# A change to a kernel

A Trainium2 kernel in raw Bass. Each change is traced through the code before it is run; then its result is given, and at the end why.

## The inputs

From the reference program:

~~~python
kernel_name = 'mk_metaformer_d1_conv_nchw512_r4_ecfa96'
~~~

The reference program's inputs, by name, type and shape:

~~~text
x: float32 [4, 128, 16, 16]
L0_conv_norm_g: float32 [128]
L0_conv_norm_b: float32 [128]
L0_conv_in_proj_w: float32 [128, 32]
L0_conv_conv_w: float32 [64, 4]
L0_conv_conv_b: float32 [64]
L0_conv_x_proj_w: float32 [34, 64]
L0_conv_dt_proj_w: float32 [64, 2]
L0_conv_dt_proj_b: float32 [64]
L0_conv_A_log: float32 [64, 16]
L0_conv_D_param: float32 [64]
L0_conv_out_proj_w: float32 [32, 64]
L0_conv_proj_w: float32 [128, 128]
L0_conv_proj_b: float32 [128]
L0_conv_skip_scale: float32 [1]
L0_ffn_router_w: float32 [16, 128]
L0_ffn_gate_w: float32 [16, 128, 256]
L0_ffn_up_w: float32 [16, 128, 256]
L0_ffn_down_w: float32 [16, 256, 128]
~~~

## The kernel

This version passes the check below. Parts that the changes do not touch are left out, as marked.

~~~python
from contextlib import ExitStack
import numpy as np
import concourse.bass as bass
from concourse import mybir
P = 128
BATCH, C, T = 4, 128, 256
CHUNKS, DM, DI = 4, 32, 64
PAIRS = CHUNKS // 2
NS = 16
RANK = 2
TAPS = 4
E, F = 16, 256
FH = F // P
N = PAIRS * T
BLK = T // P
LN2 = float(np.log(2.0))
EPS_IN, EPS = 1e-6, 1e-5
LOG1P_SCALE = 0.28174741
QUAD1 = (1.267423225, 1.1272176987)
QUAD2 = (-0.77120759, 2.0020381392)
ROOT = float(np.sqrt(LOG1P_SCALE))
STEPS = BATCH * NS
FIRST = 28
ITEMS = BATCH * E
BESIDE = STEPS - FIRST
LAG = 2
BY_PE = 2 * NS
BC_RING = 6
G_RING = 4
U_RING = HC_RING = 4
H_RING = 3
LAST_C2 = FIRST - 2
BESIDE_STEPS = {"DVE": {1: "gated", 4: "norm", 6: "tokens", 7: "top", 8: "mix"},
                "PE": {1: "out", 2: "var", 4: "centre", 5: "var_t", 7: "logits", 8: "turn", 9: "x1"},
                "ACT": {1: "sq", 2: "rstd", 4: "sq_t", 5: "rstd_t", 7: "exp", 8: "gates", 9: "x1", 10: "spread"}}
BESIDE_ITEMS = {"DVE": {0: "gated", 3: "norm", 6: "tokens", 7: "top", 8: "mix"},
                "PE": {0: "total", 1: "out", 2: "var", 4: "centre", 5: "var_t", 7: "logits", 9: "turn", 10: "x1",
                       11: "skip_D"},
                "ACT": {1: "sq", 2: "rstd", 4: "sq_t", 5: "rstd_t", 8: "exp", 9: "gates", 10: "x1"}}
BESIDE_TAIL = {"DVE": {0: "gated", 2: "norm", 4: "tokens", 5: "top", 6: "mix"},
               "PE": {0: "total", 1: "out", 2: "var", 3: "centre", 4: "var_t", 5: "logits", 7: "turn", 8: "x1"},
               "ACT": {1: "sq", 2: "rstd", 3: "sq_t", 4: "rstd_t", 6: "exp", 7: "gates", 8: "x1", 9: "spread"}}
F32, F32R, U32 = mybir.dt.float32, mybir.dt.float32r, mybir.dt.uint32
ALU, ACT = mybir.AluOpType, mybir.ActivationFunctionType
COLS = {}
_at = 0
for _name, _width in (("norm_g", 1), ("norm_b", 1), ("proj_b", 1), ("skip", 1), ("conv_w", TAPS), ("conv_b", 1),
                      ("D", 1), ("dt_b", 1), ("A_log", NS), ("in_x", P), ("in_z", P), ("bc", P), ("dt_in", P),
# ... lines 49 to 51 left out
NPACK = _at
def build(nc, x, params, gate_w, up_w, down_w, out):
    with ExitStack() as ctx:
        def sb(name, shape, dt=F32):
            return ctx.enter_context(nc.sbuf_tensor(name, shape, dt))
        bank = [ctx.enter_context(nc.psum_tensor(f"bank{i}", [P, N], F32)) for i in range(8)]
        R, H = 4, 7
        STATE_SUM = (5, 6, 6, 6)
        def da_bank(k):
            return k % 2 if k < FIRST else 0
        def c_bank(k):
            return (2, 3)[k % 2] if k < LAST_C2 else 3
        def gate_bank(n):
            return (2, 1)[n % 2]
        def up_bank(n):
            return 5 if n < BESIDE else (5, 0)[n % 2]
        def sum_bank(b):
            return 3 if b < BATCH - 1 else 7
        def before(bank_of, k):
            return max((j + 1 for j in range(k) if bank_of(j) == bank_of(k)), default=0)
        X = sb("X", [P, BATCH, T])
# ... lines 73 to 78 left out
        ident = sb("ident", [P, P])
        M = sb("M", [P, P])
        wprep = sb("wprep", [P, 3, P])
        skip_w = sb("skip_w", [P, P])
        proj_w = sb("proj_w", [P, P])
        centred_w = sb("centred_w", [P, P])
        D_w = sb("D_w", [P, P])
        bias = sb("bias", [P, 1])
        bias_c = sb("bias_c", [P, 1])
        shift = sb("shift", [P, 1])
        iota_e = sb("iota_e", [P, BLK, E])
        A = sb("A", [P, NS])
        unit = sb("unit", [P, 2 * NS])
        xm = sb("xm", [P, BATCH, T])
        sq = sb("sq", [P, BATCH, T])
        chk = sb("chk", [P, BATCH, T])
        xc = sb("xc", [P, BATCH, N])
# ... lines 96 to 98 left out
        L = sb("L", [P, BLK, E])
        top = sb("top", [P, BLK, 8])
# ... lines 101 to 105 left out
        CE = sb("CE", [E, BATCH, T])
        Gs = sb("Gs", [P, G_RING, N])
        xs = sb("xs", [P, 2, N])
# ... lines 109 to 111 left out
        hc = sb("hc", [P, HC_RING, N])
# ... lines 113 to 116 left out
        with ExitStack() as rows_ctx:
            BC_rows = rows_ctx.enter_context(nc.sbuf_tensor("BC_rows", [4 * NS, BATCH, N], F32))
        C_rows = sb("C_rows", [P, BATCH, N], F32R)
        BC_far = nc.dram_tensor("BC_far", (BATCH, 4 * NS, N), F32, kind="Internal").ap()
        CE_far = nc.dram_tensor("CE_far", (BATCH, E // 2, N), F32, kind="Internal").ap()
        var_in_w = xc[:, 0, 0:P]
        part = sq[:, 0:2, :].rearrange("p b t -> p (b t)")
        tn = xm
# ... lines 125 to 128 left out
        def half(buf, i):
            return buf[:, 2 * i:2 * i + 2, :].rearrange("p b t -> p (b t)")
        eps_in, eps, zero, rest_row, quad1, quad2 = (cst[:, i:i + 1] for i in range(6))
        def p(name):
            a, b = COLS[name]
            return par[:, a:b]
        names = ("x_in0 x_in1 par_in wg_in wu_in wd_in mean_c const0 const1 ident0 ident_r M_r D_w_r rest0 unit0 unit1 sel_r "
                 "A_r prep_r prepd_r skipw_r projw_r bias_r bias_p bias_c_r da0 shift_r "
                 "cen_r sq_r var_r ln_r rstd_r norm_r chk_r xi_r z_r tap0_r conv_r xc_r zs_r dtraw_r bc_r brow_r brow_a bch_r bcl_r pC "
                 "abs_r relu_r lz_r lw_r s1_r s2_r t1_r t2_r dt_r dtx_r "
                 "dA_r u_r scan_r hc_r red_r acc_r tot_r y_r "
                 "op_r bsq_r bvar_r bln_r brstd_r y3_r x1p_r x1_r tc_r tsq_r tvar_r tln_r trstd_r tn_r "
                 "lg_r L_r top_r topi_r topf_r ex_r sum_r w0_r w1_r eq_r ow_r ce_r tr_r ceh_r "
                 "xs_r g_r up_r th_r m_r hid_r yd_r res_r out_d "
                 ).split() \
            + [f"far{b}" for b in range(BATCH)] + [f"BC_in{i}" for i in range(BC_RING)] \
            + [f"ce_far{b}" for b in range(BATCH)] + [f"Gs_in{i}" for i in range(G_RING)]
        S = {n: ctx.enter_context(nc.semaphore(n)) for n in names}
        def by_pe(k):
            return k < BY_PE or k % NS == NS - 1
        def red_count(k):
            return sum(1 for i in range(k) if by_pe(i))
        def acc_count(k):
            return sum(1 for i in range(BY_PE, k) if not by_pe(i) and i % NS)
        def step_at(slot):
            return FIRST + slot
        def soft_turn(k):
            g, o = divmod(k - 1, 5)
            return (g + 1, o) if 0 <= g and g + 1 < BATCH else (None, None)
        def chain(engine, k):
            b, o = divmod(k, NS)
            if b - 1 not in range(BATCH):
                return None, None
            table = (BESIDE_STEPS if b == 1 else BESIDE_TAIL if b == BATCH else BESIDE_ITEMS)[engine]
            return table.get(o), b - 1
        block = ctx.enter_context(nc.Block())
        @block.sync
        def _(sp):
            for i in range(2):
                sp.dma_start(X[:, 2 * i:2 * i + 2, :], x[2 * i:2 * i + 2].rearrange("b c t -> c b t"))\
                    .then_inc(S[f"x_in{i}"], 16)
            sp.dma_start(Wg[:], gate_w.rearrange("e h f -> h e f")).then_inc(S["wg_in"], 16)
            sp.dma_start(Wu[:], up_w.rearrange("e h f -> h e f")).then_inc(S["wu_in"], 16)
            sp.dma_start(Wd[:], down_w.rearrange("e (f p) h -> p e f h", p=P)).then_inc(S["wd_in"], 16)
            def spread_bc(k):
                b, s = divmod(k, NS)
                if s == 0:
                    sp.wait_ge(S[f"far{b}"], 16)
                old = k - BC_RING
                if old >= 0:
                    sp.wait_ge(S["u_r" if old < FIRST else "hc_r"], old + 1)
                width = N if k < FIRST else 2 * N
                row = BC_far[b].rearrange("(j s w) n -> j s (w n)", w=2, j=2)[:, s:s + 1]
                for j in range(2):
                    sp.dma_start(BCs[DI * j:DI * (j + 1), k % BC_RING].rearrange("p w n -> p (w n)")[:, 0:width],
                                 row[j, :, 0:width].broadcast_to([DI, width])).then_inc(S[f"BC_in{k % BC_RING}"], 16)
            def put_rows(b):
                if b < 2:
                    sp.wait_ge(S["brow_r"], b + 1)
                else:
                    sp.wait_ge(S["brow_a"], BATCH - b)
                sp.dma_start(BC_far[b], BC_rows[:, b, :]).then_inc(S[f"far{b}"], 16)
            def put_result(b):
                sp.wait_ge(S["res_r"], b + 1)
                sp.dma_start(out[b], X[:, b, :]).then_inc(S["out_d"], 16)
            put_rows(0)
            for k in range(BC_RING):
                spread_bc(k)
            put_rows(1)
            for k in range(BC_RING, STEPS):
                spread_bc(k)
                if k in (NS // 2, NS // 2 + 1):
                    put_rows(k - NS // 2 + 2)
                if k - FIRST == E + 7:
                    put_result(0)
            for b in range(1, BATCH):
                put_result(b)
            sp.wait_ge(S["out_d"], 16 * BATCH)
        @block.gpsimd
        def _(pool):
# ... lines 209 to 215 left out
            pool.wait_ge(S["mean_c"], 1)
            g.tensor_tensor(M[:], ident[:], mean_w[:], ALU.subtract).then_inc(S["M_r"], 1)
            g.memset(var_in_w, (1.0 + EPS) / C).then_inc(S["const0"], 1)
            for i, value in enumerate((EPS_IN * EPS, EPS, 0.0, 0.0, ROOT * QUAD1[0], QUAD2[0])):
                g.memset(cst[:, i:i + 1], value).then_inc(S["const0"], 1)
            for row in (32, 96):
                pool.wait_ge(S["const0"], 7)
                if row > 32:
                    pool.wait_ge(S["rest0"], 1)
                g.memset(cst[row:row + 32, 3:4], -1.0).then_inc(S["rest0"], 1)
            pool.wait_ge(S["rest0"], 2)
            g.memset(unit[:], 0.0).then_inc(S["unit0"], 1)
            pool.wait_ge(S["unit0"], 1)
            for q in range(4):
                v = unit[32 * q:32 * q + 32, :]
                g.affine_select(out=v, in_=v, compare_op=ALU.not_equal, fill=1.0, base=0,
                                pattern=[[-1, 32]], channel_multiplier=1).then_inc(S["unit1"], 1)
            pool.wait_ge(S["unit1"], 4)
            g.iota(iota_e[:], pattern=[[0, BLK], [1, E]], base=0, channel_multiplier=0,
                   allow_small_or_imprecise_dtypes=True).then_inc(S["const1"], 1)
            pool.wait_ge(S["par_in"], 16)
            g.tensor_scalar(D_w[:], ident[:], p("D"), None, ALU.mult).then_inc(S["D_w_r"], 1)
            def scan_source(b):
                pool.wait_ge(S["dt_r"], b + 1)
                g.tensor_tensor(dtx[:, b, :], dt[:, b, :], xc[:, b, :], ALU.mult).then_inc(S["dtx_r"], 1)
            def add_relu(b):
                pool.wait_ge(S["t2_r"], b + 1)
                g.tensor_tensor(dt[:, b, :], dt[:, b, :], y[:, b, :], ALU.add).then_inc(S["dt_r"], 1)
            def scan_input(k):
                if k % NS == 0:
                    pool.wait_ge(S["dtx_r"], k // NS + 1)
                pool.wait_ge(S[f"BC_in{k % BC_RING}"], 32 * (k // BC_RING + 1))
                if k >= U_RING:
                    pool.wait_ge(S["scan_r"], k - U_RING + 1)
                g.tensor_tensor(u[:, k % U_RING], dtx[:, k // NS, :], BCs[:, k % BC_RING, 0], ALU.mult)\
                    .then_inc(S["u_r"], 1)
            def add_state(k):
                if BY_PE <= k < STEPS and not by_pe(k) and k % NS:
                    pool.wait_ge(S["hc_r"], k + 1)
                    pool.wait_ge(S["acc_r"], acc_count(k))
                    g.tensor_tensor(y[:, k // NS, :], y[:, k // NS, :], hc[:, k % HC_RING], ALU.add).then_inc(S["acc_r"], 1)
            def scale_tokens(pr):
                b = 2 * pr // E
                pool.wait_ge(S[f"Gs_in{pr % G_RING}"], 16 * (pr // G_RING + 1))
                if pr >= 2:
                    pool.wait_ge(S["up_r"], 2 * (pr - 1))
                g.tensor_tensor(xs[:, pr % 2, :].rearrange("p (e t) -> p e t", t=T),
                                tn[:, b:b + 1, :].broadcast_to([P, 2, T]),
                                Gs[:, pr % G_RING, :].rearrange("p (e t) -> p e t", t=T), ALU.mult).then_inc(S["xs_r"], 1)
            scan_source(0)
            scan_input(0)
            scan_input(1)
            for k in range(FIRST):
                scan_input(k + 2)
                gr, o = soft_turn(k - 2)
                if o == 3:
                    add_relu(gr)
                if o == 4:
                    scan_source(gr)
            scale_tokens(0)
            for n in range(ITEMS):
                k = step_at(n)
                if k + 2 < STEPS:
                    scan_input(k + 2)
                add_state(k - 1)
                if n % 2 == 0 and n + 2 < ITEMS and (n + 2) % E:
# ... lines 282 to 285 left out
        def _(act):
            a = nc.scalar
            act.dma_start(par[:], params).then_inc(S["par_in"], 16)
            a.preload_act_table_set("natural_log_exp_and_others")
            act.wait_ge(S["par_in"], 16)
            act.wait_ge(S["const0"], 7)
            a.activation(A[:], p("A_log"), ACT.Exp, bias=zero).then_inc(S["A_r"], 1)
            for i in range(2):
# ... lines 294 to 301 left out
            def gate_z(b):
                act.wait_ge(S["z_r"], 4 * (b // 2) + 3 + b % 2)
                a.activation(zs[:, b, :], bank[b][:], ACT.Silu, bias=zero).then_inc(S["zs_r"], 1)
            def present_tap(b):
                act.wait_ge(S["xi_r"], 4 * (b // 2) + 3 + b % 2)
                cw = COLS["conv_w"][0] + TAPS - 1
                a.activation(y[:, b, :], bank[4 + b][:], ACT.Copy, scale=par[:, cw:cw + 1]).then_inc(S["tap0_r"], 1)
            def convolved(b):
                i, j = divmod(b, 2)
                act.wait_ge(S["conv_r"], (TAPS - 1) * 2 * i + (TAPS - 2) * 2 + j + 1)
                a.activation(xc[:, b, :], y[:, b, :], ACT.Silu, bias=p("conv_b")).then_inc(S["xc_r"], 1)
            def round_c(b):
                act.wait_ge(S["bc_r"], b + 1)
                a.activation(C_rows[64:128, b, :], bank[b][64:128, :], ACT.Copy).then_inc(S["bch_r"], 1)
            def bc_rows(b):
                act.wait_ge(S["bc_r"], b + 1)
                a.activation(BC_rows[:, b, :], bank[b][0:4 * NS, :], ACT.Copy).then_inc(S["brow_a"], 1)
            def softplus_z(b):
                act.wait_ge(S["abs_r"], b + 1)
                act.wait_ge(S["shift_r"], 1)
                a.activation(dt[:, b, :], dt[:, b, :], ACT.Sigmoid, scale=-1.0, bias=shift[:]).then_inc(S["lz_r"], 1)
            def square_z(b):
                act.wait_ge(S["lz_r"], b + 1)
                a.activation(dtx[:, b, :], dt[:, b, :], ACT.Square, bias=zero).then_inc(S["lw_r"], 1)
# ... lines 326 to 331 left out
            def quadratic_2(b):
                if b == 0:
                    act.wait_ge(S["abs_r"], 2)
                else:
                    act.wait_ge(S["t1_r"], b + 1)
                a.activation(bank[R + 1 if b == 0 else R][:], dtx[:, b, :], ACT.Square, bias=quad2)\
                    .then_inc(S["s2_r"], 1)
# ... lines 339 to 359 left out
            def decay(k):
                if k % NS == 0:
                    act.wait_ge(S["dt_r"], k // NS + 1)
                if before(da_bank, k):
                    act.wait_ge(S["scan_r"], before(da_bank, k))
                s = k % NS
                rows = [v.rearrange("p (q t) -> p q t", t=T)[:, :, 1:T] for v in (bank[da_bank(k)][:], dt[:, k // NS, :])]
                a.activation(rows[0], rows[1], ACT.Exp, scale=A[:, s:s + 1], bias=zero).then_inc(S["dA_r"], 1)
            a.preload_act_table_set("natural_log_exp_and_others")
            act.wait_ge(S["A_r"], 2)
            act.wait_ge(S["da0"], 2)
            for k in range(2):
                decay(k)
                bc_rows(BATCH - 1 - k)
            def spread_gate(pr):
                b, i = divmod(pr, E // 2)
                if i == 0:
                    act.wait_ge(S[f"ce_far{b}"], 16)
                if pr >= G_RING:
                    act.wait_ge(S["xs_r"], pr - G_RING + 1)
                act.dma_start(Gs[:, pr % G_RING, :], CE_far[b, i:i + 1, :].broadcast_to([P, N]))\
                    .then_inc(S[f"Gs_in{pr % G_RING}"], 16)
            def back(item, b, tables):
                if item == "sq":
                    act.wait_ge(S["op_r"], b + 1)
                    a.activation(sq[:, b, :], bank[R][:, 0:T], ACT.Square, bias=zero).then_inc(S["bsq_r"], 1)
                if item == "sq_t":
                    act.wait_ge(S["tc_r"], b + 1)
                    if b == 0:
                        act.wait_ge(S["bias_c_r"], 1)
                    a.activation(sq[:, b, :], bank[R][:, 0:T], ACT.Square, bias=bias_c[:]).then_inc(S["tsq_r"], 1)
                if item in ("rstd", "rstd_t"):
                    if tables:
                        a.preload_act_table_set("natural_log_exp_and_others")
                    v_r, l_r, r_r = ("bvar_r", "bln_r", "brstd_r") if item == "rstd" else ("tvar_r", "tln_r", "trstd_r")
                    act.wait_ge(S[v_r], b + 1)
                    a.activation(sq[:, b, :], bank[R][:, T:2 * T], ACT.Ln, bias=eps).then_inc(S[l_r], 1)
                    act.wait_ge(S[l_r], b + 1)
                    a.activation(sq[:, b, :], sq[:, b, :], ACT.Exp, scale=-0.5, bias=zero).then_inc(S[r_r], 1)
                    if tables:
                        a.preload_act_table_set("exp_and_others")
                if item == "exp":
                    for i in range(BLK):
                        act.wait_ge(S["top_r"], BLK * b + i + 1)
                        a.activation(e1[:, i, :], top[:, i, 0:1], ACT.Exp, scale=-1.0, bias=top[:, i, 1:2])\
                            .then_inc(S["ex_r"], 1)
                    act.wait_ge(S["ex_r"], BLK * (b + 1))
                    a.activation(e_sum[:], e1[:], ACT.Copy, bias=1.0).then_inc(S["sum_r"], 1)
                if item == "gates":
                    act.wait_ge(S["tr_r"], BLK * (b + 1))
                    a.activation(CE[:, b, :], bank[R][0:E, 0:T], ACT.Copy, scale=0.5).then_inc(S["ceh_r"], 1)
                    act.wait_ge(S["ceh_r"], b + 1)
                    act.dma_start(CE_far[b].rearrange("g (e t) -> (g e) t", t=T), CE[:, b, :])\
                        .then_inc(S[f"ce_far{b}"], 16)
                if item == "x1":
                    act.wait_ge(S["x1p_r"], b + 1)
                    act.wait_ge(S["bias_r"], 1)
                    a.activation(X[:, b, :], bank[R][:, T:2 * T], ACT.Identity, bias=bias[:]).then_inc(S["x1_r"], 1)
                if item == "spread":
                    spread_gate(b * E // 2)
                    spread_gate(b * E // 2 + 1)
                    if b == 0:
                        spread_gate(2)
            def gate_tanh(n):
                act.wait_ge(S["g_r"], n + 1)
                if n >= 2:
                    act.wait_ge(S["hid_r"], n - 1)
                a.activation(th[:, n % 2], bank[gate_bank(n)][:], ACT.Tanh, scale=0.5, bias=zero).then_inc(S["th_r"], 1)
            for k in range(FIRST):
# ... lines 429 to 432 left out
                    square_z(gr)
                if o == 1:
                    quadratic_1(gr)
                if o == 2:
                    quadratic_2(gr)
                back(*chain("ACT", k), False)
            a.preload_act_table_set("exp_and_others")
            gate_tanh(0)
            for n in range(ITEMS):
                k = step_at(n)
                if n + 1 < ITEMS:
                    gate_tanh(n + 1)
                if k + 1 < STEPS:
                    decay(k + 1)
                back(*chain("ACT", k), True)
                if n % E == E - 2 and n // E < BATCH - 2:
                    spread_gate(n // 2 + 1)
                    spread_gate(n // 2 + 2)
                pr = n // 2 + 3
                if n % 2 == 0 and pr < ITEMS // 2 and pr % (E // 2) > 1:
                    spread_gate(pr)
        @block.vector
        def _(dve):
            v = nc.vector
            dve.wait_ge(S["unit1"], 4)
            v.tensor_copy(sel[:].rearrange("r s (j d) -> r s j d", j=2),
                          unit[:].rearrange("r (j s o) -> r s j o", j=2, o=1).broadcast_to([P, NS, 2, DI]))\
                .then_inc(S["sel_r"], 1)
            dve.wait_ge(S["A_r"], 1)
            v.tensor_scalar(A[:], A[:], -1.0, None, ALU.mult).then_inc(S["A_r"], 1)
            dve.wait_ge(S["par_in"], 16)
            dve.wait_ge(S["M_r"], 1)
            v.tensor_scalar(shift[:], p("dt_b"), -LN2, None, ALU.add).then_inc(S["shift_r"], 1)
            v.tensor_scalar(skip_w[:], M[:], p("skip"), None, ALU.mult).then_inc(S["skipw_r"], 1)
# ... lines 467 to 491 left out
            def magnitude(b):
                dve.wait_ge(S["relu_r"], b + 1)
                v.scalar_tensor_tensor(dt[:, b, :], y[:, b, :], 2.0, bank[4 + b][:], ALU.mult, ALU.subtract)\
                    .then_inc(S["abs_r"], 1)
            def positive(b):
                dve.wait_ge(S["dtraw_r"], b + 1)
                v.tensor_scalar(y[:, b, :], bank[4 + b][:], p("dt_b"), 0.0, ALU.add, ALU.max).then_inc(S["relu_r"], 1)
            def bc_rows(b):
                dve.wait_ge(S["bc_r"], b + 1)
                v.tensor_copy(BC_rows[:, b, :], bank[b][0:4 * NS, :]).then_inc(S["brow_r"], 1)
            def c_rest(b):
                dve.wait_ge(S["bch_r"], b + 1)
                v.scalar_tensor_tensor(C_rows[64:128, b, :], C_rows[64:128, b, :].bitcast(F32), rest_row[64:128],
                                       bank[b][64:128, :], ALU.mult, ALU.add).then_inc(S["bcl_r"], 1)
            def factor_1(b):
                dve.wait_ge(S["s1_r"], b + 1)
                v.scalar_tensor_tensor(part, bank[R][:], LOG1P_SCALE * QUAD1[1], dt[:, b, :], ALU.add, ALU.mult)\
                    .then_inc(S["t1_r"], 1)
            def factor_2(b):
                dve.wait_ge(S["s2_r"], b + 1)
                dve.wait_ge(S["t1_r"], b + 1)
                v.scalar_tensor_tensor(dt[:, b, :], bank[R + 1 if b == 0 else R][:], QUAD2[1], part, ALU.add, ALU.mult)\
                    .then_inc(S["t2_r"], 1)
# ... lines 515 to 523 left out
            v.tensor_tensor(dt[:, 0, :], dt[:, 0, :], y[:, 0, :], ALU.add).then_inc(S["dt_r"], 1)
# ... lines 525 to 531 left out
            def scan(k):
                dve.wait_ge(S["dA_r"], k + 1)
                dve.wait_ge(S["u_r"], k + 1)
                if k > FIRST:
                    dve.wait_ge(S["hc_r"], k)
                elif k >= H_RING:
                    dve.wait_ge(S["hc_r"], k - H_RING + 1)
                dst = h[:, k % H_RING] if k < FIRST else bank[H][:]
                v.tensor_tensor_scan(dst, bank[da_bank(k)][:], u[:, k % U_RING], 0.0, ALU.mult, ALU.add)\
                    .then_inc(S["scan_r"], 1)
            def weigh(k):
                dve.wait_ge(S["scan_r"], k + 1)
                old = k - HC_RING
                if old >= 0 and by_pe(old):
                    dve.wait_ge(S["red_r"], red_count(old + 1))
                elif old >= 0 and old % NS:
                    dve.wait_ge(S["acc_r"], acc_count(old + 1))
                dst = y[:, k // NS, :] if k >= BY_PE and k % NS == 0 else hc[:, k % HC_RING]
                if k < FIRST:
                    dve.wait_ge(S["pC"], k + 1)
                    v.tensor_tensor(dst, h[:, k % H_RING], bank[c_bank(k)][:], ALU.mult).then_inc(S["hc_r"], 1)
                else:
                    v.tensor_tensor(dst, BCs[:, k % BC_RING, 1], bank[H][:], ALU.mult).then_inc(S["hc_r"], 1)
            def back(item, b):
                if item == "gated":
                    if b < BY_PE // NS:
                        dve.wait_ge(S["red_r"], NS * (b + 1))
                    else:
                        dve.wait_ge(S["tot_r"], b - BY_PE // NS + 1)
                    v.tensor_tensor(y[:, b, :], zs[:, b, :], bank[STATE_SUM[b]][:], ALU.mult).then_inc(S["y_r"], 1)
                if item == "norm":
                    dve.wait_ge(S["brstd_r"], b + 1)
                    v.tensor_tensor(chk[:, b, :], bank[R][:, 0:T], sq[:, b, :], ALU.mult).then_inc(S["y3_r"], 1)
                if item == "tokens":
                    dve.wait_ge(S["trstd_r"], b + 1)
                    v.scalar_tensor_tensor(tn[:, b, :], bank[R][:, 0:T], bias_c[:], sq[:, b, :], ALU.add, ALU.mult)\
                        .then_inc(S["tn_r"], 1)
                if item == "top":
                    dve.wait_ge(S["lg_r"], b + 1)
                    v.tensor_copy(L[:].rearrange("p i e -> p (i e)"), bank[R][:, 0:BLK * E]).then_inc(S["L_r"], 1)
                    dve.wait_ge(S["L_r"], b + 1)
                    for i in range(BLK):
                        v.max(top[:, i, :], L[:, i, :]).then_inc(S["top_r"], 1)
                    for i in range(BLK):
                        dve.wait_ge(S["top_r"], BLK * b + i + 1)
                        v.max_index(topi[:, i, :], top[:, i, :], L[:, i, :]).then_inc(S["topi_r"], 1)
                    dve.wait_ge(S["topi_r"], BLK * (b + 1))
                    v.tensor_copy(topf, topi[:, :, 0:2]).then_inc(S["topf_r"], 1)
                    dve.wait_ge(S["topf_r"], b + 1)
                    for j in range(2):
                        v.tensor_tensor(oh[:, j], iota_e[:], topf[:, :, j:j + 1].broadcast_to([P, BLK, E]),
                                        ALU.is_equal).then_inc(S["eq_r"], 1)
                if item == "mix":
                    dve.wait_ge(S["sum_r"], b + 1)
                    v.reciprocal(w01[:, :, 0:1], e_sum[:]).then_inc(S["w0_r"], 1)
                    dve.wait_ge(S["w0_r"], b + 1)
                    v.tensor_tensor(w01[:, :, 1:2], e1[:], w01[:, :, 0:1], ALU.mult).then_inc(S["w1_r"], 1)
                    dve.wait_ge(S["eq_r"], 2 * (b + 1))
                    v.tensor_tensor(oh[:, 0], oh[:, 0], w01[:, :, 0:1].broadcast_to([P, BLK, E]), ALU.mult)\
                        .then_inc(S["ow_r"], 1)
                    dve.wait_ge(S["w1_r"], b + 1)
                    v.tensor_tensor(second, oh[:, 1], w01[:, :, 1:2].broadcast_to([P, BLK, E]), ALU.mult)\
                        .then_inc(S["ow_r"], 1)
                    dve.wait_ge(S["ow_r"], 2 * (b + 1))
                    v.tensor_tensor(combine[:], oh[:, 0], second, ALU.add).then_inc(S["ce_r"], 1)
            def gate(n):
                dve.wait_ge(S["th_r"], n + 1)
                v.scalar_tensor_tensor(th[:, n % 2], th[:, n % 2], 1.0, bank[gate_bank(n)][:], ALU.add, ALU.mult)\
                    .then_inc(S["m_r"], 1)
            def hidden(n):
                dve.wait_ge(S["up_r"], n + 1)
                dve.wait_ge(S["m_r"], n + 1)
                if n >= 4:
                    dve.wait_ge(S["yd_r"], n - 3)
                v.tensor_tensor(hid[:, n % 4], th[:, n % 2], bank[up_bank(n)][:], ALU.mult).then_inc(S["hid_r"], 1)
            def result(b):
                dve.wait_ge(S["yd_r"], (b + 1) * E)
                dve.wait_ge(S["x1_r"], b + 1)
                v.tensor_tensor(X[:, b, :], X[:, b, :], bank[sum_bank(b)][:, 0:T], ALU.add).then_inc(S["res_r"], 1)
            for k in range(FIRST):
                scan(k)
                gr, o = soft_turn(k)
                if o == 2:
                    factor_1(gr)
                if o == 3:
                    factor_2(gr)
                back(*chain("DVE", k))
                if k:
                    weigh(k - 1)
            weigh(FIRST - 1)
            for n in range(ITEMS):
                k = step_at(n)
                gate(n)
                if k < STEPS:
                    scan(k)
                hidden(n)
                if k < STEPS:
                    weigh(k)
                if n % E == 1 and n >= E:
                    result(n // E - 1)
                back(*chain("DVE", k))
            result(BATCH - 1)
        @block.tensor
        def _(pe):
            t = nc.tensor
            def mm(o, w, r, name, start=True, stop=True):
                return t.matmul(o, w, r, start=start, stop=stop).then_inc(S[name], 1)
            def keep_warm(count, b):
                for _ in range(count):
                    t.matmul(bank[b][:, 0:P], mean_w[:], mean_w[:], start=True, stop=True)
            pe.wait_ge(S["mean_c"], 1)
            keep_warm(11, 6)
            pe.wait_ge(S["M_r"], 1)
            for i in range(2):
                pe.wait_ge(S[f"x_in{i}"], 16)
                mm(bank[i][:], M[:], half(X, i), "cen_r")
            pe.wait_ge(S["const0"], 7)
            for i in range(2):
                pe.wait_ge(S["sq_r"], i + 1)
# ... lines 651 to 678 left out
            for i in range(2):
# ... lines 680 to 682 left out
                for b in (2 * i, 2 * i + 1):
                    pe.wait_ge(S["zs_r"], b + 1)
                    mm(bank[b][:], p("bc"), xc[:, b, :], "bc_r")
            def skip_D(b):
                if b == 0:
                    pe.wait_ge(S["D_w_r"], 1)
                    pe.wait_ge(S["t2_r"], 1)
                elif b == 1:
                    pe.wait_ge(S["abs_r"], BATCH)
                else:
                    pe.wait_ge(S["y_r"], b)
                t.matmul(bank[STATE_SUM[b]][:], D_w[:], xc[:, b, :], start=True, stop=False)
            def sum_state(k):
                b, s = divmod(k, NS)
                if s == 0:
                    skip_D(b)
                pe.wait_ge(S["hc_r"], k + 1)
                mm(bank[STATE_SUM[b]][:], ident[:], hc[:, k % HC_RING], "red_r", False, k < BY_PE and s == NS - 1)
            def spread_c(k):
                if before(c_bank, k):
                    pe.wait_ge(S["hc_r"], before(c_bank, k))
                else:
                    pe.wait_ge(S["brow_a"], 2 - k)
                mm(bank[c_bank(k)][:], sel[64:128, k % NS, :], C_rows[64:128, k // NS, :], "pC")
            pe.wait_ge(S["sel_r"], 1)
            pe.wait_ge(S["abs_r"], BATCH)
            keep_warm(16, 7)
            pe.wait_ge(S["bcl_r"], 2)
            spread_c(0)
            def back(item, b):
                r, r2 = bank[R][:, 0:T], bank[R][:, T:2 * T]
                if item == "skip_D" and b + 1 < BATCH:
                    skip_D(b + 1)
                if item == "total" and b >= BY_PE // NS:
                    sum_state(NS * (b + 1) - 1)
                    pe.wait_ge(S["acc_r"], acc_count(NS * (b + 1)))
                    mm(bank[STATE_SUM[b]][:], ident[:], y[:, b, :], "tot_r", False, True)
                if item == "out":
                    if b == 0:
                        pe.wait_ge(S["t2_r"], BATCH)
                        pe.wait_ge(S["skipw_r"], 1)
                    pe.wait_ge(S["y_r"], b + 1)
                    t.matmul(r, wprep[:, 0, :], y[:, b, 0:T], start=True, stop=False)
                    t.matmul(r, wprep[:, 1, :], y[:, b, T:2 * T], start=False, stop=False)
                    mm(r, skip_w[:], chk[:, b, :], "op_r", False, True)
                if item == "var":
                    pe.wait_ge(S["bsq_r"], b + 1)
                    mm(r2, mean_w[:], sq[:, b, :], "bvar_r")
                if item == "centre":
                    pe.wait_ge(S["y3_r"], b + 1)
                    t.matmul(r, centred_w[:], chk[:, b, :], start=True, stop=False)
                    mm(r, M[:], X[:, b, :], "tc_r", False, True)
                if item == "var_t":
                    pe.wait_ge(S["tsq_r"], b + 1)
                    mm(r2, mean_w[:], sq[:, b, :], "tvar_r")
                if item == "logits":
                    pe.wait_ge(S["tn_r"], b + 1)
                    for j in range(BLK):
                        o_ = t.matmul(bank[R][:, j * E:(j + 1) * E], tn[:, b, j * P:(j + 1) * P], p("router"),
                                      start=True, stop=True)
                    o_.then_inc(S["lg_r"], 1)
                if item == "turn":
                    pe.wait_ge(S["ce_r"], b + 1)
                    for j in range(BLK):
                        t.transpose(bank[R][0:E, j * P:(j + 1) * P], combine[:, j, :], ident[:]).then_inc(S["tr_r"], 1)
                if item == "x1":
                    pe.wait_ge(S["ceh_r"], b + 1)
                    t.matmul(r2, proj_w[:], chk[:, b, :], start=True, stop=False)
                    mm(r2, ident[:], X[:, b, :], "x1p_r", False, True)
            def gate(n):
                b, e = divmod(n, E)
                if n == 0:
                    pe.wait_ge(S["wg_in"], 16)
                if e == 0:
                    pe.wait_ge(S["tn_r"], b + 1)
                j = before(gate_bank, n)
                if j:
                    pe.wait_ge(S["m_r"], j)
                elif n == 0:
                    pe.wait_ge(S["hc_r"], LAST_C2 - 1)
                else:
                    pe.wait_ge(S["scan_r"], FIRST)
                for f in range(FH):
                    o = t.matmul(bank[gate_bank(n)][:, f * T:(f + 1) * T], Wg[:, e, f * P:(f + 1) * P], tn[:, b, :],
                                 start=True, stop=True)
                o.then_inc(S["g_r"], 1)
            def up(n):
                b, e = divmod(n, E)
                pr, j = divmod(n, 2)
                ts = slice(j * T, (j + 1) * T)
                pe.wait_ge(S["xs_r"], pr + 1)
                i = before(up_bank, n)
                if i:
                    pe.wait_ge(S["hid_r"], i)
                elif n == 0:
                    pe.wait_ge(S["y_r"], 1)
                    pe.wait_ge(S["wu_in"], 16)
                else:
                    pe.wait_ge(S["scan_r"], STEPS)
                for f in range(FH):
                    o = t.matmul(bank[up_bank(n)][:, f * T:(f + 1) * T], Wu[:, e, f * P:(f + 1) * P],
                                 xs[:, pr % 2, ts], start=True, stop=True)
                o.then_inc(S["up_r"], 1)
            def down(n):
                b, e = divmod(n, E)
                pe.wait_ge(S["hid_r"], n + 1)
                if n == 0:
                    pe.wait_ge(S["wd_in"], 16)
                    pe.wait_ge(S["hc_r"], FIRST)
                elif e == 0 and b < BATCH - 1:
                    pe.wait_ge(S["res_r"], b)
                elif e == 0:
                    pe.wait_ge(S["hc_r"], STEPS)
                for f in range(FH):
                    o = t.matmul(bank[sum_bank(b)][:, 0:T], Wd[:, e, f, :], hid[:, n % 4, f * T:(f + 1) * T],
                                 start=e == 0 and f == 0, stop=e == E - 1 and f == FH - 1)
                o.then_inc(S["yd_r"], 1)
            for k in range(FIRST):
                if k == FIRST - 1:
                    gate(0)
                back(*chain("PE", k))
                if k + 1 < FIRST:
                    spread_c(k + 1)
                if k:
                    sum_state(k - 1)
                if k < FIRST - 4:
                    keep_warm(1, 7)
            for n in range(ITEMS):
                k = step_at(n)
                if n + 1 < ITEMS:
                    gate(n + 1)
                up(n)
                back(*chain("PE", k))
                if n >= LAG:
                    down(n - LAG)
                if k - 1 < BY_PE:
                    sum_state(k - 1)
            for n in range(ITEMS - LAG, ITEMS):
                down(n)
def kernel(**inputs):
    import concourse.bacc as bacc
    from concourse.bass_utils import run_bass_kernel_spmd as run
    a = {k.removeprefix("L0_"): np.asarray(v) for k, v in inputs.items()}
    par = np.zeros((P, NPACK), np.float32)
    def put(name, m, row=0, col=0):
        c0 = COLS[name][0] + col
        par[row:row + m.shape[0], c0:c0 + m.shape[1]] = m
# ... lines 830 to 857 left out
    args = [nc.dram_tensor(k, v.shape, F32, kind="ExternalInput").ap() for k, v in arrays.items()]
    out = nc.dram_tensor("out", (BATCH, C, T), F32, kind="ExternalOutput").ap()
# ... lines 860 to 863 left out
~~~

## The check

Each version is built for the chip and then run in the instruction-level simulator with its race detector on. The run must end, and the outputs must be finite and agree with the reference within bounds. A version can fail by a data race, a semaphore race, a deadlock, NaN or inf, wrong values, a read of memory that it has not written, or a refusal by the build. The simulator fills memory that was never written with NaN and refuses most reads of bytes that still belong to an earlier tile.

## Change 1, to the kernel above

~~~diff
--- before.py
+++ after.py
@@ -20,26 +20,22 @@
 QUAD2 = (-0.77120759, 2.0020381392)
 ROOT = float(np.sqrt(LOG1P_SCALE))
 STEPS = BATCH * NS
-FIRST = 28
+FIRST = 27
 ITEMS = BATCH * E
 BESIDE = STEPS - FIRST
 LAG = 2
-BY_PE = 2 * NS
 BC_RING = 6
 G_RING = 4
 U_RING = HC_RING = 4
 H_RING = 3
 LAST_C2 = FIRST - 2
-BESIDE_STEPS = {"DVE": {1: "gated", 4: "norm", 6: "tokens", 7: "top", 8: "mix"},
-                "PE": {1: "out", 2: "var", 4: "centre", 5: "var_t", 7: "logits", 8: "turn", 9: "x1"},
-                "ACT": {1: "sq", 2: "rstd", 4: "sq_t", 5: "rstd_t", 7: "exp", 8: "gates", 9: "x1", 10: "spread"}}
-BESIDE_ITEMS = {"DVE": {0: "gated", 3: "norm", 6: "tokens", 7: "top", 8: "mix"},
-                "PE": {0: "total", 1: "out", 2: "var", 4: "centre", 5: "var_t", 7: "logits", 9: "turn", 10: "x1",
-                       11: "skip_D"},
-                "ACT": {1: "sq", 2: "rstd", 4: "sq_t", 5: "rstd_t", 8: "exp", 9: "gates", 10: "x1"}}
-BESIDE_TAIL = {"DVE": {0: "gated", 2: "norm", 4: "tokens", 5: "top", 6: "mix"},
-               "PE": {0: "total", 1: "out", 2: "var", 3: "centre", 4: "var_t", 5: "logits", 7: "turn", 8: "x1"},
-               "ACT": {1: "sq", 2: "rstd", 3: "sq_t", 4: "rstd_t", 6: "exp", 7: "gates", 8: "x1", 9: "spread"}}
+BESIDE_STEPS = {"DVE": {1.5: "gated", 4: "norm", 6: "tokens", 6.5: "top", 7: "mix", 8.5: "xs"},
+                "PE": {1: "out", 1.5: "var", 3.5: "centre", 4: "var_t", 5.5: "logits", 6.5: "turn", 7: "gates", 14: "x1"},
+                "ACT": {1: "sq", 2: "rstd", 3: "sq_t", 4: "rstd_t", 5: "exp", 6: "gates", 10: "spread", 14: "x1"}}
+BESIDE_ITEMS = {"DVE": {0.5: "gated", 2: "norm", 5: "tokens", 6: "top", 7: "mix"},
+                "PE": {0.25: "total", 0.5: "out", 1.5: "var", 3: "centre", 3.5: "var_t", 6: "logits", 8: "turn",
+                       12: "x1", 13: "skip_D"},
+                "ACT": {1.25: "sq", 1: "rstd", 3.25: "sq_t", 4: "rstd_t", 7.25: "exp", 8.25: "gates", 12: "x1"}}
 F32, F32R, U32 = mybir.dt.float32, mybir.dt.float32r, mybir.dt.uint32
 ALU, ACT = mybir.AluOpType, mybir.ActivationFunctionType
 COLS = {}
@@ -86,6 +82,7 @@
         bias = sb("bias", [P, 1])
         bias_c = sb("bias_c", [P, 1])
         shift = sb("shift", [P, 1])
+        one_row = sb("one_row", [E, 2, P])
         iota_e = sb("iota_e", [P, BLK, E])
         A = sb("A", [P, NS])
         unit = sb("unit", [P, 2 * NS])
@@ -132,7 +129,7 @@
         def p(name):
             a, b = COLS[name]
             return par[:, a:b]
-        names = ("x_in0 x_in1 par_in wg_in wu_in wd_in mean_c const0 const1 ident0 ident_r M_r D_w_r rest0 unit0 unit1 sel_r "
+        names = ("x_in0 x_in1 par_in wg_in wu_in wd_in mean_c const0 const1 ident0 ident_r M_r D_w_r rest0 unit0 unit1 sel_r row0 one_row_r G0_r "
                  "A_r prep_r prepd_r skipw_r projw_r bias_r bias_p bias_c_r da0 shift_r "
                  "cen_r sq_r var_r ln_r rstd_r norm_r chk_r xi_r z_r tap0_r conv_r xc_r zs_r dtraw_r bc_r brow_r brow_a bch_r bcl_r pC "
                  "abs_r relu_r lz_r lw_r s1_r s2_r t1_r t2_r dt_r dtx_r "
@@ -145,22 +142,26 @@
             + [f"ce_far{b}" for b in range(BATCH)] + [f"Gs_in{i}" for i in range(G_RING)]
         S = {n: ctx.enter_context(nc.semaphore(n)) for n in names}
         def by_pe(k):
-            return k < BY_PE or k % NS == NS - 1
+            return k <= NS or k % NS == NS - 1 or (k < FIRST and k % 2 == 0)
+        def opens_y(k):
+            return not by_pe(k) and not any(not by_pe(j) for j in range(k - k % NS, k))
         def red_count(k):
             return sum(1 for i in range(k) if by_pe(i))
         def acc_count(k):
-            return sum(1 for i in range(BY_PE, k) if not by_pe(i) and i % NS)
+            return sum(1 for i in range(k) if not by_pe(i) and not opens_y(i))
+        def gates_in(pr):
+            return 16 * sum(1 for i in range(1, pr + 1) if i % G_RING == pr % G_RING)
         def step_at(slot):
             return FIRST + slot
         def soft_turn(k):
             g, o = divmod(k - 1, 5)
             return (g + 1, o) if 0 <= g and g + 1 < BATCH else (None, None)
-        def chain(engine, k):
+        def chain(engine, k, late=0):
             b, o = divmod(k, NS)
             if b - 1 not in range(BATCH):
                 return None, None
-            table = (BESIDE_STEPS if b == 1 else BESIDE_TAIL if b == BATCH else BESIDE_ITEMS)[engine]
-            return table.get(o), b - 1
+            table = (BESIDE_STEPS if b == 1 else BESIDE_ITEMS)[engine]
+            return table.get(o + late), b - 1
         block = ctx.enter_context(nc.Block())
         @block.sync
         def _(sp):
@@ -231,6 +232,10 @@
                 g.affine_select(out=v, in_=v, compare_op=ALU.not_equal, fill=1.0, base=0,
                                 pattern=[[-1, 32]], channel_multiplier=1).then_inc(S["unit1"], 1)
             pool.wait_ge(S["unit1"], 4)
+            g.memset(one_row[:], 0.0).then_inc(S["row0"], 1)
+            pool.wait_ge(S["row0"], 1)
+            g.affine_select(out=one_row[:], in_=one_row[:], compare_op=ALU.not_equal, fill=1.0, base=0,
+                            pattern=[[-1, 2], [0, P]], channel_multiplier=1).then_inc(S["one_row_r"], 1)
             g.iota(iota_e[:], pattern=[[0, BLK], [1, E]], base=0, channel_multiplier=0,
                    allow_small_or_imprecise_dtypes=True).then_inc(S["const1"], 1)
             pool.wait_ge(S["par_in"], 16)
@@ -250,15 +255,17 @@
                 g.tensor_tensor(u[:, k % U_RING], dtx[:, k // NS, :], BCs[:, k % BC_RING, 0], ALU.mult)\
                     .then_inc(S["u_r"], 1)
             def add_state(k):
-                if BY_PE <= k < STEPS and not by_pe(k) and k % NS:
+                if 0 <= k < STEPS and not by_pe(k) and not opens_y(k):
                     pool.wait_ge(S["hc_r"], k + 1)
                     pool.wait_ge(S["acc_r"], acc_count(k))
                     g.tensor_tensor(y[:, k // NS, :], y[:, k // NS, :], hc[:, k % HC_RING], ALU.add).then_inc(S["acc_r"], 1)
             def scale_tokens(pr):
                 b = 2 * pr // E
-                pool.wait_ge(S[f"Gs_in{pr % G_RING}"], 16 * (pr // G_RING + 1))
+                pool.wait_ge(S[f"Gs_in{pr % G_RING}"], gates_in(pr))
                 if pr >= 2:
                     pool.wait_ge(S["up_r"], 2 * (pr - 1))
+                else:
+                    pool.wait_ge(S["xs_r"], 1)
                 g.tensor_tensor(xs[:, pr % 2, :].rearrange("p (e t) -> p e t", t=T),
                                 tn[:, b:b + 1, :].broadcast_to([P, 2, T]),
                                 Gs[:, pr % G_RING, :].rearrange("p (e t) -> p e t", t=T), ALU.mult).then_inc(S["xs_r"], 1)
@@ -272,7 +279,7 @@
                     add_relu(gr)
                 if o == 4:
                     scan_source(gr)
-            scale_tokens(0)
+                add_state(k - 1)
             for n in range(ITEMS):
                 k = step_at(n)
                 if k + 2 < STEPS:
@@ -396,7 +403,7 @@
                     a.activation(sq[:, b, :], bank[R][:, T:2 * T], ACT.Ln, bias=eps).then_inc(S[l_r], 1)
                     act.wait_ge(S[l_r], b + 1)
                     a.activation(sq[:, b, :], sq[:, b, :], ACT.Exp, scale=-0.5, bias=zero).then_inc(S[r_r], 1)
-                    if tables:
+                    if tables or item == "rstd_t":
                         a.preload_act_table_set("exp_and_others")
                 if item == "exp":
                     for i in range(BLK):
@@ -416,10 +423,8 @@
                     act.wait_ge(S["bias_r"], 1)
                     a.activation(X[:, b, :], bank[R][:, T:2 * T], ACT.Identity, bias=bias[:]).then_inc(S["x1_r"], 1)
                 if item == "spread":
-                    spread_gate(b * E // 2)
-                    spread_gate(b * E // 2 + 1)
-                    if b == 0:
-                        spread_gate(2)
+                    spread_gate(1)
+                    spread_gate(2)
             def gate_tanh(n):
                 act.wait_ge(S["g_r"], n + 1)
                 if n >= 2:
@@ -436,16 +441,16 @@
                 if o == 2:
                     quadratic_2(gr)
                 back(*chain("ACT", k), False)
-            a.preload_act_table_set("exp_and_others")
             gate_tanh(0)
             for n in range(ITEMS):
                 k = step_at(n)
                 if n + 1 < ITEMS:
                     gate_tanh(n + 1)
+                back(*chain("ACT", k, 0.25), True)
                 if k + 1 < STEPS:
                     decay(k + 1)
                 back(*chain("ACT", k), True)
-                if n % E == E - 2 and n // E < BATCH - 2:
+                if n % E == E - 2 and n + 2 < ITEMS:
                     spread_gate(n // 2 + 1)
                     spread_gate(n // 2 + 2)
                 pr = n // 2 + 3
@@ -544,9 +549,11 @@
                 old = k - HC_RING
                 if old >= 0 and by_pe(old):
                     dve.wait_ge(S["red_r"], red_count(old + 1))
-                elif old >= 0 and old % NS:
+                elif old >= 0 and not opens_y(old):
                     dve.wait_ge(S["acc_r"], acc_count(old + 1))
-                dst = y[:, k // NS, :] if k >= BY_PE and k % NS == 0 else hc[:, k % HC_RING]
+                if opens_y(k):
+                    dve.wait_ge(S["dt_r"], k // NS + 1)
+                dst = y[:, k // NS, :] if opens_y(k) else hc[:, k % HC_RING]
                 if k < FIRST:
                     dve.wait_ge(S["pC"], k + 1)
                     v.tensor_tensor(dst, h[:, k % H_RING], bank[c_bank(k)][:], ALU.mult).then_inc(S["hc_r"], 1)
@@ -554,10 +561,10 @@
                     v.tensor_tensor(dst, BCs[:, k % BC_RING, 1], bank[H][:], ALU.mult).then_inc(S["hc_r"], 1)
             def back(item, b):
                 if item == "gated":
-                    if b < BY_PE // NS:
-                        dve.wait_ge(S["red_r"], NS * (b + 1))
+                    if b == 0:
+                        dve.wait_ge(S["red_r"], NS)
                     else:
-                        dve.wait_ge(S["tot_r"], b - BY_PE // NS + 1)
+                        dve.wait_ge(S["tot_r"], b)
                     v.tensor_tensor(y[:, b, :], zs[:, b, :], bank[STATE_SUM[b]][:], ALU.mult).then_inc(S["y_r"], 1)
                 if item == "norm":
                     dve.wait_ge(S["brstd_r"], b + 1)
@@ -594,6 +601,11 @@
                         .then_inc(S["ow_r"], 1)
                     dve.wait_ge(S["ow_r"], 2 * (b + 1))
                     v.tensor_tensor(combine[:], oh[:, 0], second, ALU.add).then_inc(S["ce_r"], 1)
+                if item == "xs":
+                    dve.wait_ge(S["G0_r"], 1)
+                    v.tensor_tensor(xs[:, 0, :].rearrange("p (e t) -> p e t", t=T), tn[:, 0:1, :].broadcast_to([P, 2, T]),
+                                    bank[up_bank(0)][:].rearrange("p (e t) -> p e t", t=T), ALU.mult)\
+                        .then_inc(S["xs_r"], 1)
             def gate(n):
                 dve.wait_ge(S["th_r"], n + 1)
                 v.scalar_tensor_tensor(th[:, n % 2], th[:, n % 2], 1.0, bank[gate_bank(n)][:], ALU.add, ALU.mult)\
@@ -609,26 +621,29 @@
                 dve.wait_ge(S["x1_r"], b + 1)
                 v.tensor_tensor(X[:, b, :], X[:, b, :], bank[sum_bank(b)][:, 0:T], ALU.add).then_inc(S["res_r"], 1)
             for k in range(FIRST):
+                back(*chain("DVE", k))
                 scan(k)
                 gr, o = soft_turn(k)
                 if o == 2:
                     factor_1(gr)
                 if o == 3:
                     factor_2(gr)
-                back(*chain("DVE", k))
+                back(*chain("DVE", k, 0.5))
                 if k:
                     weigh(k - 1)
-            weigh(FIRST - 1)
             for n in range(ITEMS):
                 k = step_at(n)
                 gate(n)
+                if n % E == 2 and n >= E:
+                    result(n // E - 1)
                 if k < STEPS:
                     scan(k)
+                if n == 0:
+                    weigh(FIRST - 1)
+                back(*chain("DVE", k, 0.5))
                 hidden(n)
                 if k < STEPS:
                     weigh(k)
-                if n % E == 1 and n >= E:
-                    result(n // E - 1)
                 back(*chain("DVE", k))
             result(BATCH - 1)
         @block.tensor
@@ -697,7 +712,7 @@
                 if s == 0:
                     skip_D(b)
                 pe.wait_ge(S["hc_r"], k + 1)
-                mm(bank[STATE_SUM[b]][:], ident[:], hc[:, k % HC_RING], "red_r", False, k < BY_PE and s == NS - 1)
+                mm(bank[STATE_SUM[b]][:], ident[:], hc[:, k % HC_RING], "red_r", False, k == NS - 1)
             def spread_c(k):
                 if before(c_bank, k):
                     pe.wait_ge(S["hc_r"], before(c_bank, k))
@@ -713,7 +728,7 @@
                 r, r2 = bank[R][:, 0:T], bank[R][:, T:2 * T]
                 if item == "skip_D" and b + 1 < BATCH:
                     skip_D(b + 1)
-                if item == "total" and b >= BY_PE // NS:
+                if item == "total":
                     sum_state(NS * (b + 1) - 1)
                     pe.wait_ge(S["acc_r"], acc_count(NS * (b + 1)))
                     mm(bank[STATE_SUM[b]][:], ident[:], y[:, b, :], "tot_r", False, True)
@@ -745,6 +760,13 @@
                     pe.wait_ge(S["ce_r"], b + 1)
                     for j in range(BLK):
                         t.transpose(bank[R][0:E, j * P:(j + 1) * P], combine[:, j, :], ident[:]).then_inc(S["tr_r"], 1)
+                if item == "gates":
+                    pe.wait_ge(S["one_row_r"], 1)
+                    pe.wait_ge(S["ceh_r"], 1)
+                    for e in range(2):
+                        o_ = t.matmul(bank[up_bank(0)][:, e * T:(e + 1) * T], one_row[:, e, :], CE[:, 0, :],
+                                      start=True, stop=True)
+                    o_.then_inc(S["G0_r"], 1)
                 if item == "x1":
                     pe.wait_ge(S["ceh_r"], b + 1)
                     t.matmul(r2, proj_w[:], chk[:, b, :], start=True, stop=False)
@@ -759,7 +781,7 @@
                 if j:
                     pe.wait_ge(S["m_r"], j)
                 elif n == 0:
-                    pe.wait_ge(S["hc_r"], LAST_C2 - 1)
+                    pe.wait_ge(S["hc_r"], LAST_C2)
                 else:
                     pe.wait_ge(S["scan_r"], FIRST)
                 for f in range(FH):
@@ -798,24 +820,29 @@
                                  start=e == 0 and f == 0, stop=e == E - 1 and f == FH - 1)
                 o.then_inc(S["yd_r"], 1)
             for k in range(FIRST):
-                if k == FIRST - 1:
+                back(*chain("PE", k))
+                if k == FIRST - 2:
                     gate(0)
-                back(*chain("PE", k))
+                if k == NS:
+                    sum_state(k - 1)
                 if k + 1 < FIRST:
                     spread_c(k + 1)
-                if k:
+                back(*chain("PE", k, 0.5))
+                if 0 < k != NS and by_pe(k - 1):
                     sum_state(k - 1)
-                if k < FIRST - 4:
+                if k < NS - 1:
                     keep_warm(1, 7)
             for n in range(ITEMS):
                 k = step_at(n)
+                back(*chain("PE", k, 0.25))
                 if n + 1 < ITEMS:
                     gate(n + 1)
                 up(n)
                 back(*chain("PE", k))
                 if n >= LAG:
                     down(n - LAG)
-                if k - 1 < BY_PE:
+                back(*chain("PE", k, 0.5))
+                if k - 1 < STEPS and by_pe(k - 1) and k % NS:
                     sum_state(k - 1)
             for n in range(ITEMS - LAG, ITEMS):
                 down(n)
~~~

### Trace

1. The diff, hunk by hunk.
 - Constants: `FIRST` 28→27, so `LAST_C2` is 25 and `BESIDE` 37. `BY_PE` and `BESIDE_TAIL` go. The other two tables get fractional keys plus "gates" (PE) and "xs" (DVE).
 - `one_row` [16, 2, 128] in SBUF, and semaphores `row0`, `one_row_r`, `G0_r`.
 - `by_pe`, `opens_y`, `acc_count`, `gates_in`, `chain(..., late)`.
 - Pool: fill of `one_row`, `add_state` from step 0, `scale_tokens` waits, `scale_tokens(0)` removed.
 - ACT: table preload moved, "spread" now issues pairs 1 and 2 only, a `0.25` call, a wider `n % E == E - 2` guard.
 - DVE: `weigh` into `y` by `opens_y`, `gated` waits, new "xs" reading bank 5 and writing `xs[:, 0]`, `result` moved to `n % E == 2`, `weigh(26)` moved into n = 0.
 - PE: `sum_state` order, "total" for every batch that uses the items table, "gates" writing bank 5, `gate(0)` at k = 25 with `hc_r` ≥ 25, `keep_warm` for k < 15.

2. Is any table key never visited? The step loop covers k = 16..26. DVE and PE are called there with late 0 and 0.5, ACT with 0. STEPS keys on ACT are whole; PE has 1, 1.5, 3.5, 4, 5.5, 6.5, 7; DVE has 1.5, 4, 6, 6.5, 7, 8.5. Key 14 ("x1") is k = 30, n = 3, in the item loop. ITEMS keys on PE end in 0, .25 or .5, on ACT in 0 or .25, on DVE in 0 or .5; each suffix is called. Batch 3 runs at k = 64..77, n ≤ 50. Every item is issued.

3. Partition of the sums. PE takes k = 0..16, 18, 20, 22, 24, 26, 31, 47, 63. `opens_y` holds at 17, 32 and 48. Pool adds 19, 21, 23, 25, 27..30 (8 for batch 1), then 33..46 and 49..62. `sum_state(15)` runs at PE k = 16; `0 < k != NS` skips it later. `sum_state(16)` at k = 17 opens bank 6 through `skip_D(1)`. `sum_state(26)` runs at n = 0; 31 runs in "total", since `k % NS` is 0 at k = 32. Each contribution is added once.

4. Does `weigh(17)` overwrite a live `y[:, 1]`? `dve.wait_ge(S["dt_r"], k // NS + 1)` waits for 2, after `add_relu(1)` read it. Pool's add of 19 waits `hc_r` ≥ 20, after `weigh(17)`. `hc` slot reuse: `weigh(30)` waits `red_count(27)`, met by `sum_state(26)`; `weigh(27)` waits `acc_count(24)` = 3, met by the adds of 19, 21 and 23. Closed.

5. Could the batch 0 chain deadlock? `gated` waits `red_r` ≥ 16, from PE k = 16. "out" waits `y_r`, from DVE k = 17 before `weigh(16)`; PE's next `spread_c(18)` needs `hc_r` ≥ 17, which follows. "centre" (PE 19.5) waits for "norm" at the head of DVE 20; "var_t" at PE 20 follows "sq_t" at ACT 19. "logits" (PE 21.5) waits for "tokens" at the head of DVE 22. "exp" (ACT 21) waits for "top" at DVE 22.5 behind `scan(22)`, whose decay must already be issued: the printed item loop issues `decay(k + 1)`, while the matching step-loop lines (429 to 432) are left out. "turn" (PE 22.5) waits for "mix" at the head of DVE 23. "gates" on ACT 22 waits for the turn. No cycle in the printed lines.

6. Bank 2 for `gate(0)`: the last step on bank 2 is 24, since `c_bank(25)` and `c_bank(26)` are both 3. `hc_r` ≥ 25 means `weigh(24)` has finished. `spread_c(26)` needs `hc_r` ≥ 26, from DVE iteration 26, and that does not wait for the gate. Closed.

7. New "gates" on PE: `one_row[:, e, :]` [16, 128] and `CE[:, 0, :]` [16, 256] give [128, 256] in bank 5. `one_row_r` and `ceh_r` order both operands. The affine value p − e leaves a one only in row e. Bank 5's earlier reader is `gated`, and "out" already waited `y_r` ≥ 1 on this queue. DVE "xs" waits `G0_r` and takes one PSUM input; `up(0)` waits `xs_r` ≥ 1 before overwriting bank 5. Closed.

8. Can Pool's increment of `xs_r` come before DVE's? `scale_tokens(1)` has the new `pool.wait_ge(S["xs_r"], 1)`, and `scale_tokens(2)` waits `up_r` ≥ 2. The order holds. `gates_in`: pair 4 expects 16 on `Gs_in0` because pair 0 no longer uses it; pair 5 expects 32 on `Gs_in1`. The counts match.

9. Now the DRAM round trip of the gates. ACT "gates" at k = 22 issues `act.dma_start(CE_far[b]..., CE[:, b, :]).then_inc(S[f"ce_far{b}"], 16)`. The readers are in `spread_gate(pr)`:
 `b, i = divmod(pr, E // 2)`
 `if i == 0: act.wait_ge(S[f"ce_far{b}"], 16)`
 Before the change, "spread" began with `spread_gate(0)`, so i was 0 and ACT waited on `ce_far0`; pairs 1 to 7 inherited that wait. Now it calls `spread_gate(1)` and `spread_gate(2)`: i is 1 and 2. Pairs 3 to 7 also have i > 0. The diff does not touch `spread_gate`.

10. Does another wait on `ce_far0` exist? In the printed lines `ce_far` is waited on only in `spread_gate`, and pair 0 is now never spread. For pairs 8, 16 and 24, issued at n = 14, 30 and 46, i is 0, so batches 1 to 3 keep their wait. For batch 0 the increment of 16 has no waiter.

11. Does the ACT queue itself order the write before the read? Both are `act.dma_start`. On DMA engines the Trainium skill states that a DMA reading bytes an earlier DMA writes can see stale data even on the same engine and queue, and that only the completion semaphore orders them. `ceh_r` orders the ACTIVATE before the write is issued, not the write's landing. PE "gates" reads `CE` in SBUF, so `G0_r` and `xs_r` say nothing about `CE_far`. The wait at the head of `spread_gate` for slot reuse needs `pr >= G_RING`, so pairs 1 and 2 lack even that. The write of `CE_far[0]` and the read of `CE_far[0, 1:2]` into `Gs[:, 1]` are unordered.

12. Could time hide it? Four scan steps separate the issues, so the values probably arrive in time and `scale_tokens(1)` probably reads good gates. That is timing, not an order; for this DMA read of what an earlier DMA wrote, the race detector needs a path through a semaphore, and none is printed.

13. Remaining places, briefly. Bank 4: "out" of batch 1 (k = 32.5) waits `y_r` ≥ 2; DVE's `gate(5)` before it waits `th_r` ≥ 6, from an ACTIVATE behind "x1" of k = 30 in ACT's FIFO. Bank 6: `skip_D(2)` at k = 45 waits `y_r` ≥ 2. `down(16)` at PE n = 18 waits `res_r` ≥ 1; `result(0)` at DVE n = 18 needs `yd_r` ≥ 16, from PE n = 17. `up(37)` on bank 0 waits `scan_r` ≥ 64, and `scan(63)` is at n = 36. Table sets: "rstd_t" at k = 20 switches to `exp_and_others`, which has both Exp and Tanh. All close. `one_row` adds 1 KiB per partition; the total cannot be formed.

14. Weighing: the sums, the banks and the chain hold up. The one fault is the wait on `ce_far0` that left with `spread_gate(0)`. It is missing on every schedule, so the forecast is a data race on `CE_far[0]` in DRAM between ACT's write and its broadcast read.

Verdict before the run: it fails with a data race (chance of passing: 9 in 100).

### Result

The version failed with a data race.

~~~text
RaceCondition: Single-core race (core 0)
READ(CE_far) without proper synchronization with prior op WRITE(CE_far) that updates ce_far0 to 16, but this READ only waited on ce_far0 >= 0. Both are SDMA packets (numbered per (queue, engine) ring, over the whole run, in the order their producers registered them): prior is packets on HWDGE queue of Activation (qActDynamicHW) engines 0,1,2,3,4,5,6,7,8,9,10,11,12,13,14,15 (#1 on engine 0); current is packets on HWDGE queue of Activation (qActDynamicHW) engines 0,1,2,3,4,5,6,7,8,9,10,11,12,13,14,15 (#2 on engine 0): the two DMAs spray these bytes over their engines differently (or the simulato [cut]
Prior Instruction I-890 : ACT DMACopy wait:S[ceh_r]>=1 out=[dt.float32@CE_far_set:[[256, 16], [1, 256]]] in=[dt.float32@CE_set:[[1024, 16], [1, 256]]] queue=qActDynamicHW mode=Copy oob_is_err=True cce_op=AluOpType.bypass single_packet=False ant_dge_precooked=True  update:S[ce_far0]+=16
Current Instruction I-897 : ACT DMACopy out=[dt.float32@Gs_set+512:[[2048, 128], [1, 512]]] in=[dt.float32@CE_far_set+512:[[0, 128], [1, 512]]] queue=qActDynamicHW mode=Copy oob_is_err=True cce_op=AluOpType.bypass single_packet=False ant_dge_precooked=True  update:S[Gs_in1]+=16
~~~

## Trying a fix

Steps 9 to 11 found this fault. I-890 is ACT's write of `CE_far[0]`, raising `ce_far0` to 16; I-897, whose target is `Gs_in1`, is `spread_gate(1)`, which skips the wait because `i` is 1. The ring text is cut. The repair must wait at batch 0's first spread pair; later batches still start at pair 0.

~~~diff
--- before.py
+++ after.py
@@ -381,5 +381,5 @@
             def spread_gate(pr):
                 b, i = divmod(pr, E // 2)
-                if i == 0:
+                if i == (1 if b == 0 else 0):
                     act.wait_ge(S[f"ce_far{b}"], 16)
                 if pr >= G_RING:
~~~

`spread_gate(1)` now waits for all 16 increments before its read is issued, and pairs 2 to 7 follow that wait on ACT. Pairs 8, 16 and 24 keep theirs. The write is issued at k = 22 on the same engine, before the wait at k = 26, so no cycle arises, and no count or space changes. The remaining risk is a second fault in the item loop, which the first run barely reached; its printed waits seem to close. Chance of passing: 87 in 100.

The patched version passed the check.

The run confirms the repair in the simulator, with no second fault showing; the patched version was not run on a chip. The patch cures the fault and keeps pair 0 on PE and DVE. It brings back the order that the kernel had before the change: at k = 26 ACT issues the first broadcast read only once `ce_far0` has reached 16. No other printed place needs the same mend. The pass proves none of the change's other hunks alone.

## Why change 1 failed

By the Trainium skill's page on DMA engines, a DMA that reads what an earlier DMA wrote can see stale data even on the same engine and queue; only the completion semaphore orders them. Before the change, the wait made for pair 0 protected every later pair of batch 0, since ACT issued them after it. A chip could read stale gates here, though four scan steps lie between the issues (not run).

The trace in hindsight. The forecast of a data race was right, and steps 9 to 11 decided it. Step 12 was right that the distance in time is no order. Step 5 leaned on left-out lines for the step loop's `decay` calls and said so. The patched version's pass settles that doubt for the simulator, along with the deadlock and bank questions of steps 4 to 8 and 13.

To carry over. When a change stops issuing the first item of a series, check whether a wait guarded by that item's index was the one the later items inherited, and whether a DMA that reads what another DMA wrote is still issued only after a wait for the full count of that DMA's completion semaphore.
